# A change to a kernel

A Trainium2 kernel in raw Bass. Each change is traced through the code before it is run; then its result is given, and at the end why.

## The inputs

The reference program's inputs, by name, type and shape:

~~~text
x: float32 [8, 512, 256]
ctx_1024: float32 [8, 1024, 256]
g_xattn: float32 [1]
g_ffn: float32 [1]
L0_xattn_Wq: float32 [256, 512]
L0_xattn_Wk: float32 [256, 512]
L0_xattn_Wv: float32 [256, 512]
L0_xattn_Wo: float32 [512, 256]
L0_xattn_bo: float32 [256]
L0_ffn_router_weight: float32 [8, 256]
L0_ffn_ff_pre_act_weight: float32 [8, 1024, 256]
L0_ffn_gate_weight: float32 [8, 1024, 256]
L0_ffn_ff_post_act_weight: float32 [8, 256, 1024]
~~~

## The kernel

This version passes the check below. Parts that the changes do not touch are left out, as marked.

~~~python
from contextlib import ExitStack
import concourse.bass as bass
from concourse import mybir
from concourse.bass import ds
F32 = mybir.dt.float32
F32R = mybir.dt.float32r
BF16 = mybir.dt.bfloat16
I32 = mybir.dt.int32
U32 = mybir.dt.uint32
ALU = mybir.AluOpType
ACT = mybir.ActivationFunctionType
AX = mybir.AxisListType
P = 128
B, N, D = 8, 512, 256
M = 1024
H, DH = 8, 64
INNER = H * DH
T = B * N
KC = D // P
QT = N // P
KT = M // P
UNITS = H * QT
PAIRS = H // 2
SCALE = DH ** -0.5
LN_EPS = 1e-5
E = 8
GROUPS = P // E
GT = T // GROUPS
FF = 1024
FC = FF // P
EPS = 1.1920929e-07
CAPACITY = (T * 2 * 5 + 4 * E - 1) // (4 * E)
WEIGHT_BITS = 30
CHUNK = 256
ST = CHUNK // P
MOST_CHUNKS = 2 * T // CHUNK + 2 * E
PAD = 2 * CHUNK
ROWS = T + PAD
RW = D + 4
JOBS = {
    0: [("k", 1, 0), ("q", 1, 0)], 2: [("k", 1, 1), ("v", 0, 3)], 4: [("w", 1, 0), ("w", 1, 1)],
    6: [("w", 1, 2), ("w", 1, 3)], 8: [("v", 1, 0), ("q", 2, 0)], 10: [("v", 1, 1), ("k", 2, 0)],
    12: [("k", 2, 1), ("v", 1, 2)], 14: [("v", 1, 3), ("h", 0, 0)], 15: [("h", 1, 0)],
    16: [("q", 3, 0)], 17: [("l", 0, 0)], 18: [("k", 3, 0), ("k", 3, 1)],
    20: [("w", 0, 0), ("w", 0, 1)], 22: [("w", 0, 2), ("w", 0, 3)], 24: [("x", 0, 0), ("x", 1, 0)],
    25: [("r", 0, 0)], 26: [("q", 0, 0), ("v", 0, 0)], 28: [("v", 0, 1), ("k", 0, 0)],
    30: [("k", 0, 1), ("v", 0, 2)],
}
LN_STEPS = 6
GATE_STEPS = 27
RANK_STEPS = 5
CONSTS = 16
NEXT_FROM = 24
END_STEPS = 27
class Body:
    def __init__(self, b, prev, own, nxt, offset, before):
        self.b, self.prev, self.own, self.nxt, self.before = b, prev, own, nxt, before
        self.offset = offset
        self.steps, place = [], offset
        for u in range(UNITS if own or nxt else END_STEPS):
            mine = []
            if u % 2 == 1 and (prev if u < 5 else own):
                mine.append(("o", ((u - 5) % UNITS) // 2, 0))
            for job in JOBS.get(u, []):
                if job[0] in "hlr" or job[:2] == ("w", 1):
                    wanted = prev
# ... lines 67 to 75 left out
        self.where = {job: c for step in self.steps for job, c in step}
    def results(self, u):
        if u > 0:
            return self.steps[u - 1]
        return [(job, c - RING) for job, c in self.before.steps[-1]] if self.before else []
    def of(self, b):
        return Body(b, self.prev, self.own, self.nxt, self.offset, self.before)
    def place(self, job):
        if job[0] != "x" and (job[1] > 0 or job == ("v", 0, 3)):
            return self.where[job]
        return self.before.where[job] - RING
RING = Body(1, True, True, True, 0, None).end
START = Body(-1, False, False, True, RING, None)
FIRST = Body(0, False, True, True, START.end - RING, START)
MIDDLE = Body(1, True, True, True, FIRST.end - RING, None)
MIDDLE.before = MIDDLE
LAST = Body(B - 1, True, True, False, MIDDLE.end - RING, MIDDLE)
END = Body(B, True, False, False, LAST.end - RING, LAST)
assert RING % 2 == 0 and MIDDLE.end - RING == FIRST.end - RING
def at(b, per_batch, n):
    return b * per_batch + n
def until(eng, sem, value):
    if not isinstance(value, int) or value > 0:
        eng.wait_ge(sem, value)
def build(nc, x, ctx_t, g_attn, g_ffn, wq, wk, wv, wo, bo, rw_t, w1_t, wg_t, w2_t, out):
    lists = nc.dram_tensor("lists", (E * ROWS, RW), F32, kind="Internal").ap()
    weights_of = nc.dram_tensor("weights_of", (E * ROWS, 1), F32, kind="Internal").ap()
    with ExitStack() as ctx:
        def sem(name):
            return ctx.enter_context(nc.semaphore(name))
        def tile(where, name, shape, dt=F32):
            return where.enter_context(nc.sbuf_tensor(name, shape, dt))
        ident = tile(ctx, "ident", [P, P])
# ... lines 109 to 115 left out
        attn = ExitStack()
        wq_h = tile(attn, "wq_h", [P, KC, INNER], F32R)
# ... lines 118 to 121 left out
        wv_l = tile(attn, "wv_l", [P, KC, INNER], F32R)
        wo_h = tile(attn, "wo_h", [P, H, D], F32R)
        wo_l = tile(attn, "wo_l", [P, H, D], F32R)
        k_st = tile(attn, "k_st", [P, 2, 2, M], F32R)
        q_h = tile(attn, "q_h", [P, 2, 2, N], F32R)
        q_l = tile(attn, "q_l", [P, 2, 2, N], F32R)
        ctx_raw = tile(attn, "ctx_raw", [P, KC, M // 2])
        h_flat = ctx_raw[:, :, :].rearrange("p c m -> p (c m)")
        h_t = h_flat.rearrange("p (q c t) -> p q c t", c=KC, t=P)
# ... lines 131 to 137 left out
        xt_h = tile(attn, "xt_h", [P, KC, N], F32R)
        xt_l = tile(attn, "xt_l", [P, KC, N], F32R)
        v_hl = tile(attn, "v_hl", [P, KT, H, P], F32R)
        probs = tile(attn, "probs", [P, 2, M])
        pt_h = tile(attn, "pt_h", [P, 2, KT, 2 * P], F32R)
        pt_l = tile(attn, "pt_l", [P, 2, KT, 2 * P], F32R)
        ot_h = tile(attn, "ot_h", [P, H // 2, N], F32R)
        ot_l = tile(attn, "ot_l", [P, H // 2, N], F32R)
        neg_max = tile(attn, "neg_max", [P, 2])
        row_sum = tile(attn, "row_sum", [P, 2])
        row_rec = tile(attn, "row_rec", [P, 2])
        earlier = tile(attn, "earlier", [P, P], BF16)
        ones = tile(attn, "ones", [P, P], BF16)
        chosen = tile(attn, "chosen", [P, QT, E], BF16)
# ... lines 152 to 197 left out
        scores = banks.enter_context(nc.psum_tensor("scores", [P, 2, M], F32))
        turned = banks.enter_context(nc.psum_tensor("turned", [P, KT, P], F32))
        ring = banks.enter_context(nc.psum_tensor("ring", [P, 2, 512], F32))
        banks.close()
        banks = ExitStack()
        ffn1 = banks.enter_context(nc.psum_tensor("ffn1", [P, 4, 2, CHUNK], F32))
        e_turned = banks.enter_context(nc.psum_tensor("e_turned", [P, KC, CHUNK], F32))
        ffn2 = banks.enter_context(nc.psum_tensor("ffn2", [P, ST, 512], F32))
        misc = banks.enter_context(nc.psum_tensor("misc", [P, 512], F32))
# ... lines 207 to 213 left out
        waited = sem("waited")
# ... lines 215 to 220 left out
        scores_done = sem("scores_done")
        neg_done = sem("neg_done")
        exp_done = sem("exp_done")
        rec_done = sem("rec_done")
# ... lines 225 to 227 left out
        pt_lo = sem("pt_lo")
        filled = sem("filled")
        drained = [sem("drained0"), sem("drained1")]
# ... lines 231 to 282 left out
        def alone(eng):
            eng.sem_inc(waited, 1)
        def wait_filled(eng, body, c):
            eng.wait_ge(filled, at(body.b, RING, c + 1))
        def wait_drained(eng, body, c):
            until(eng, drained[c % 2], at(body.b, RING // 2, c // 2 + 1))
        def wait_all_drained(eng, body, places):
            for bank in range(2):
                of_bank = [c for c in places if c % 2 == bank]
                if of_bank:
                    wait_drained(eng, body, max(of_bank))
        def batches(eng, run):
            run(START)
            run(FIRST)
            with eng.Fori(1, B - 1) as b:
                run(MIDDLE.of(b))
            run(LAST)
            run(END)
        def wait_hi(eng, kind, b, n):
            eng.wait_ge(hi_done[kind], at(b, hi_events[kind], n + 1))
        def of_batch(body, job, u):
            kind, i, j = job
            b = body.b
            if kind == "o":
                return (b - 1 if u < 5 else b), i
            if u >= NEXT_FROM:
                b = b + 1
            return b, {"q": i, "k": 2 * i + j, "v": 4 * i + j, "x": i}[kind]
        def load_w(eng, i, e):
            w = (w1_t, wg_t, w2_t)[i]
            k = w.shape[0] // E
            eng.dma_start(w_raw[i][:, :].rearrange("p (c n) -> p c n", c=k // P),
                          w[ds(e * k, k), :].rearrange("(c p) n -> p c n", p=P))\
                .then_inc(w_loaded[i], 16)
# ... lines 317 to 325 left out
        def _(sp):
            def load_x(b, dst, s):
                sp.dma_start(dst[:, :, :], x[ds(b * N, N), :].rearrange("(q p) d -> p q d", p=P))\
                    .then_inc(s, 16)
            def load_ctx(b, half):
                src = ctx_t[ds(b * D, D), half * (M // 2):(half + 1) * (M // 2)]
                sp.dma_start(ctx_raw[:, :, :], src.rearrange("(c p) m -> p c m", p=P))\
                    .then_inc(ctx_loaded, 16)
            def store_sum(b):
                sp.dma_start(out[ds(b * N, N), :].rearrange("(q p) d -> p q d", p=P), x_sum[:, :, :])\
                    .then_inc(sum_stored, 16)
# ... lines 337 to 364 left out
            def run(body):
                b = body.b
                if body is START:
                    start()
                    return
                if body.nxt:
                    wait_filled(sp, body, body.place(("v", 0, 0)))
                    alone(sp)
                    load_x(b + 1, x_in, x_loaded)
                if body.prev:
                    wait_drained(sp, body, body.where[("w", 1, 3)])
                    alone(sp)
                    store_sum(b - 1)
                if body.prev:
                    sp.wait_ge(sum_stored, at(b, 16, 0))
                    alone(sp)
                    sp.wait_ge(normed[1], at(b, QT, 0))
                    alone(sp)
                else:
                    load_wo()
                if body.own:
                    load_x(b, x_sum, sum_loaded)
                if body.nxt:
                    sp.wait_ge(ctx_split, at(b, 2, 2))
                    alone(sp)
                    if body.prev:
                        wait_filled(sp, body, body.where[("l", 0, 0)])
                        alone(sp)
                    load_ctx(b + 1, 0)
                    sp.wait_ge(ctx_split, at(b, 2, 3))
                    alone(sp)
                    load_ctx(b + 1, 1)
                elif body.own:
                    wait_filled(sp, body, body.where[("k", 3, 1)])
                    alone(sp)
                    for i in range(3):
                        load_w(sp, i, 0)
# ... lines 402 to 408 left out
            def load_rows(row):
                sp.dma_start(e_rows[:, :, :],
                             lists[ds(row, CHUNK), :].rearrange("(q p) c -> p q c", p=P))\
                    .then_inc(rows_loaded, 16)
# ... lines 413 to 443 left out
        def _(pool):
            def const(ins):
                ins.then_inc(consts, 1)
# ... lines 447 to 503 left out
            def power(which, b):
                pool.wait_ge(var_done[which], at(b, 1, 1))
                nc.gpsimd.tensor_tensor(norm[:, which, 1, :], norm[:, which, 0, :], minus_half[:, :],
                                        ALU.pow).then_inc(pow_done[which], 1)
# ... lines 508 to 522 left out
            def run(body):
                b = body.b
                for u in range(len(body.steps)):
                    if body.own if u > 1 else body.prev:
                        k = u % 2
                        pool.wait_ge(rec_done, at(b, UNITS, u - 1))
                        alone(pool)
                        nc.gpsimd.tensor_scalar(probs[:, k, :], probs[:, k, :], row_rec[:, k:k + 1],
                                                1.0, ALU.mult, ALU.mult).then_inc(scaled, 1)
                    if body is FIRST and u == 3:
                        more_consts()
                    if body is END and u == 13:
                        make_pads()
                    if body.prev:
                        if u == 9:
                            power(1, b - 1)
                        if u == 12:
                            pool.wait_ge(first_pads, 16 * E)
                            normalise(1, b - 1, x_sum, rows)
                        if body.own and 27 <= u < 27 + QT:
                            for k in range(2):
                                scatter(b - 1, 2 * (u - 27) + k)
                        if u == UNITS - 1:
                            pool.wait_ge(listed, at(b - 1, 16 * 2 * QT, 16 * 2 * QT))
                            alone(pool)
                    if body.own and u == 15:
                        pool.wait_ge(sum_loaded, at(b, 16, 16))
                        pool.wait_ge(bias_done, 1)
                        nc.gpsimd.tensor_tensor(
                            x_sum[:, :, :], x_sum[:, :, :],
                            bias_o[:, :].unsqueeze(1).to_broadcast([P, QT, D]), ALU.add)\
                            .then_inc(biased, 1)
                    if body.nxt:
                        if u == 14:
                            power(0, b + 1)
                        if u == 17:
                            normalise(0, b + 1, x_in, x_in)
                        if u == 20:
                            if body.own:
                                wait_filled(pool, body, body.where[("k", 3, 1)])
                            split_ctx(b + 1, 0)
                        if u == 23:
                            split_ctx(b + 1, 1)
                if body is END:
                    for i in range(2 * QT):
                        scatter(b - 1, i)
# ... lines 569 to 628 left out
            for parity in range(2):
                expert(E - 2 + parity, parity, parity == 0)
        def passes(out_, st, mv, start, stop):
            (sh, sl), (mh, ml) = st, mv
            nc.tensor.matmul(out_, sh, mh, start=start, stop=False)
            nc.tensor.matmul(out_, sh, ml, start=False, stop=False)
            return nc.tensor.matmul(out_, sl, mh, start=False, stop=stop)
        @block.tensor
        def _(pe):
            pe.sem_inc(e_turned_done, 1)
            pe.sem_inc(ffn1_done, 1)
            pe.sem_inc(ffn2_done, 1)
            def make_scores(body, u):
                b, h, q = body.b, u // QT, u % QT
                buf, ab = (h // 2) % 2, h % 2
                if u % (2 * QT) == 0:
                    wait_all_drained(pe, body, [body.place(("q", h // 2, 0))] +
                                     [body.place(("k", h // 2, keys)) for keys in range(2)])
                until(pe, exp_done, at(b, UNITS, u - 1))
                for part in (q_h, q_l):
                    for half in range(2):
                        cols = slice(half * 512, (half + 1) * 512)
                        last = nc.tensor.matmul(scores[:, u % 2, cols],
                                                part[:, buf, ab, q * P:(q + 1) * P],
                                                k_st[:, buf, ab, cols],
                                                start=part is q_h, stop=part is q_l)
                last.then_inc(scores_done, 1)
            def turn(body, n):
                pe.wait_ge(scaled, at(body.b, UNITS, n + 1))
                for j in range(2):
                    until(pe, pt_lo, at(body.b, 2 * UNITS, 2 * n - 1 + j))
                    for kt in range(4 * j, 4 * j + 4):
                        last = nc.tensor.transpose(turned[:, kt, :],
                                                   probs[:, n % 2, kt * P:(kt + 1) * P], ident[:, :])
                    last.then_inc(turned_done, 1)
            def wait_for_job(body, u, what):
                kind, i, j = what
                b = body.b
                reads = []
                if kind == "o":
                    m = i - 2 * H if u < 5 else i
                    pe.wait_ge(pt_lo, at(b, 2 * UNITS, 4 * m + 4))
                    if i % H == 0:
                        reads = [body.place(("v", i // H, keys)) for keys in range(4)]
                if kind == "w":
                    if body is FIRST and j == 0:
                        pe.wait_ge(weights_split, 5)
                    reads = [body.where[("o", H * i + H - 2 + j // 2, 0)]]
                if kind == "x":
                    pe.wait_ge(normed[0], at(b + 1, QT, QT))
                if what in (("v", 0, 0), ("k", 0, 1)):
                    pe.wait_ge(ctx_split, at(b + 1, 2, 1 + j))
                    if body is START and kind == "v":
                        pe.wait_ge(weights_split, 3)
                if kind == "q" and i == 0:
                    reads = [body.where[("x", 0, 0)], body.where[("x", 1, 0)]]
                    if body is START:
                        pe.wait_ge(weights_split, 1)
                if kind == "h":
                    pe.wait_ge(normed[1], at(b - 1, QT, 2 * i + 2))
                if kind == "l":
                    reads = [body.where[("h", 0, 0)], body.where[("h", 1, 0)]]
                if kind == "r":
                    pe.wait_ge(chosen_done, at(b - 1, 1, 1))
                return reads
            def do_job(what, bank):
# ... lines 695 to 742 left out
                        last = nc.tensor.matmul(bank[:, QT * E:(QT + 1) * E], ones[:, :],
                                                chosen[:, q, :], start=q == 0, stop=q == QT - 1)
                if kind == "o":
                    h, m = i // 2, i % 2
                    for kt in range(KT):
                        for part in (pt_h, pt_l):
                            last = nc.tensor.matmul(bank[:, 0:2 * P], v_hl[:, kt, h, :],
                                                    part[:, m, kt, :],
                                                    start=kt == 0 and part is pt_h,
                                                    stop=kt == KT - 1 and part is pt_l)
                last.then_inc(filled, 1)
            def run(body):
                for u, jobs in enumerate(body.steps):
                    if body.own:
                        make_scores(body, u)
                    for what, c in jobs:
                        reads = wait_for_job(body, u, what)
                        wait_all_drained(pe, body, reads + [c - 2])
                        do_job(what, ring[:, c % 2, :])
                    if body.prev if u < 2 else body.own:
                        turn(body, u - 2)
# ... lines 764 to 835 left out
        def _(act):
            act.sem_inc(y_done[0], 1)
            def hi(dst, src):
                return nc.scalar.activation(dst, src, ACT.Copy)
            def split_raw(i, raw, dst, loads):
                act.wait_ge(raw_loaded[i], 16 * loads)
                hi(dst, raw).then_inc(raw_hi, 1)
            def drain(body, u, what, c):
                kind, i, j = what
                if kind in "lrw":
                    return
                bank = ring[:, c % 2, :]
                wait_filled(act, body, c)
                if kind == "h":
                    hi(h_flat[:, i * 512:(i + 1) * 512], bank)\
                        .then_inc(drained[c % 2], 1)
                    return
                if kind == "q":
                    for ab in range(2):
                        for half in range(2):
                            last = nc.scalar.activation(q_h[half * DH:(half + 1) * DH, i % 2, ab, :],
                                                        bank[ab * DH:(ab + 1) * DH, :], ACT.Copy,
                                                        scale=SCALE)
                if kind == "k":
                    for ab in range(2):
                        head = slice(ab * DH, (ab + 1) * DH)
                        last = hi(k_st[head, i % 2, ab, j * 512:(j + 1) * 512], bank[head, :])
                if kind == "v":
                    last = hi(v_hl[:, 2 * j:2 * j + 2, 4 * i:4 * i + 4, 0:DH],
                              bank.rearrange("p (t h d) -> p t h d", t=2, d=DH))
                if kind == "o":
                    toks = slice((i % 2) * 2 * P, (i % 2 + 1) * 2 * P)
                    last = hi(ot_h[:, (i // 2) % 4, toks], bank[:, 0:2 * P])
                if kind == "x":
                    last = hi(xt_h[:, i, :], bank)
                last.then_inc(hi_done[kind], 1)
            def run(body):
                b = body.b
                for u in range(len(body.steps)):
                    jobs = body.results(u)
                    for what, c in jobs[:1]:
                        drain(body, u - 1, what, c)
                    if body.prev if u < 3 else body.own:
                        n = u - 3
                        toks = slice((n % 2) * P, (n % 2 + 1) * P)
                        for j in range(2):
                            act.wait_ge(turned_done, at(b, 2 * UNITS, 2 * n + j + 1))
                            keys = slice(4 * j, 4 * j + 4)
                            hi(pt_h[:, (n // 2) % 2, keys, toks], turned[:, keys, :])\
                                .then_inc(pt_hi, 1)
                    if body.prev and u == 19:
                        wait_drained(act, body, body.where[("l", 0, 0)])
                        nc.scalar.activation(gate[:, 1, :, :], gate[:, 0, :, :], ACT.Exp)\
                            .then_inc(gate_exp, 1)
                    for what, c in jobs[1:]:
                        drain(body, u - 1, what, c)
                    if body is END and u == 8:
                        wait_filled(act, body, body.where[("w", 1, 3)])
                        for i in range(3):
                            act.wait_ge(w_loaded[i], 16)
                            hi(w_h[0][i][:, :], w_raw[i][:, :]).then_inc(w_first_hi, 1)
                    if body is START and u in (19, 25):
                        flat = x_sum[:, :, :].rearrange("p q d -> p (q d)")
                        parts = (wq_h, probs[:, 0, :]), (wk_h, probs[:, 1, :]), (wv_h, flat)
                        for i in ((0,) if u == 19 else (1, 2)):
                            dst, raw = parts[i]
                            split_raw(i, raw, dst[:, :, :].rearrange("p c n -> p (c n)"), 1)
                    if body is FIRST and u in (5, 8):
                        half = (u - 5) // 3
                        split_raw(3 + half, x_sum[:, :, :], wo_h[:, half * 4:half * 4 + 4, :], 2)
                    if body.own if u > 0 else body.prev:
                        k = (u - 1) % 2
                        act.wait_ge(neg_done, at(b, UNITS, u))
                        nc.scalar.activation(probs[:, k, :], scores[:, k, :], ACT.Exp,
                                             bias=neg_max[:, k:k + 1],
                                             accum_out=row_sum[:, k:k + 1])\
                            .then_inc(exp_done, 1)
            act.wait_ge(small_loaded, 64)
            nc.scalar.activation(tanh_g[:, :], tanh_g[:, :], ACT.Tanh).then_inc(tanh_done, 1)
            batches(act, run)
            act.wait_ge(pads_ready, 3)
            pad_lists(act, 1)
            act.wait_ge(fw_done, 1)
            for e in range(E):
                act.dma_start(weights_of[e * ROWS:e * ROWS + T, :]
                              .rearrange("(c k) o -> c (k o)", k=GT),
                              by_expert[e * GROUPS:(e + 1) * GROUPS, :]).then_inc(fw_stored, 16)
            def finish(n):
                act.wait_ge(weight_here, n * (16 * ST))
                act.wait_ge(ffn2_done, n * ST)
                act.wait_ge(added, n * (16 * ST))
                nc.scalar.activation(y[:, 0, :], ffn2[:, 0, 0:D], ACT.Copy,
                                     scale=y_weight[:, 0:1]).then_inc(y_done[0], 1)
# ... lines 929 to 951 left out
        def _(v):
# ... lines 953 to 955 left out
            def lo(dst, src, hi_part):
                return nc.vector.tensor_tensor(dst, src, hi_part.bitcast(F32), ALU.subtract)
            def split_raw(i, raw, dst, hi_part):
                v.wait_ge(raw_hi, i + 1)
                lo(dst, raw, hi_part).then_inc(weights_split, 1)
            def layer(which, b, src, part):
                var, y0, w0, w1, scale, shift = (norm[:, which, k, :] for k in range(6))
                def after(n):
                    v.wait_ge(ln_seq[which], at(b, LN_STEPS, n))
# ... lines 965 to 994 left out
                def step(ins):
                    ins.then_inc(gate_seq, 1)
                def wide(t):
                    return t.unsqueeze(2).to_broadcast([P, QT, E])
                def twice(t):
                    return t.unsqueeze(1).to_broadcast([P, 2, QT])
# ... lines 1001 to 1063 left out
                def after(n):
                    v.wait_ge(rank_seq, at(b, RANK_STEPS, n))
# ... lines 1066 to 1085 left out
            def drain(body, u, what, c):
                kind, i, j = what
                bank = ring[:, c % 2, :]
                if kind == "h":
                    return
                if kind == "r":
                    place_rows(body, c)
                    return
                if kind == "l":
                    logits = bank[:, 0:QT * E].rearrange("p (q e) -> p q e", e=E)
                    wait_filled(v, body, c)
                    nc.vector.reduce_max(gate1[:, 2, :], logits, AX.X).then_inc(gate_seq, 1)
                    v.wait_ge(gate_seq, at(body.b - 1, GATE_STEPS, 1))
                    nc.vector.tensor_tensor(gate[:, 0, :, :], logits,
                                            gate1[:, 2, :].unsqueeze(2).to_broadcast([P, QT, E]),
                                            ALU.subtract).then_inc(drained[c % 2], 1)
                    return
                if kind == "w":
                    if i == 0:
                        v.wait_ge(biased, at(body.b, 1, 1))
                        v.wait_ge(tanh_done, 1)
                    if i == 1:
                        v.wait_ge(neg_done, at(body.b, UNITS, 0))
                    wait_filled(v, body, c)
                    part = x_sum[:, j, :]
                    nc.vector.scalar_tensor_tensor(part, bank[:, 0:D], tanh_g[:, 0:1], part,
                                                   ALU.mult, ALU.add).then_inc(drained[c % 2], 1)
                    return
                b, n = of_batch(body, what, u)
                wait_hi(v, kind, b, n)
                if kind == "q":
                    for ab in range(2):
                        for half in range(2):
                            head = slice(ab * DH, (ab + 1) * DH)
                            last = nc.vector.scalar_tensor_tensor(
                                q_l[half * DH:(half + 1) * DH, i % 2, ab, :], bank[head, :], SCALE,
                                q_h[head, i % 2, ab, :].bitcast(F32), ALU.mult, ALU.subtract)
                if kind == "k":
                    for ab in range(2):
                        head, other = slice(ab * DH, (ab + 1) * DH), slice((1 - ab) * DH, (2 - ab) * DH)
                        keys = slice(j * 512, (j + 1) * 512)
                        last = lo(k_st[other, i % 2, ab, keys], bank[head, :],
                                  k_st[head, i % 2, ab, keys])
                if kind == "v":
                    part = v_hl[:, 2 * j:2 * j + 2, 4 * i:4 * i + 4, :]
                    last = lo(part[:, :, :, DH:P], bank.rearrange("p (t h d) -> p t h d", t=2, d=DH),
                              part[:, :, :, 0:DH])
                if kind == "o":
                    toks = slice((i % 2) * 2 * P, (i % 2 + 1) * 2 * P)
                    last = lo(ot_l[:, (i // 2) % 4, toks], bank[:, 0:2 * P],
                              ot_h[:, (i // 2) % 4, toks])
                if kind == "x":
                    last = lo(xt_l[:, i, :], bank, xt_h[:, i, :])
                last.then_inc(drained[c % 2], 1)
            def low_turned(b, n, j):
                keys, toks = slice(4 * j, 4 * j + 4), slice((n % 2) * P, (n % 2 + 1) * P)
                v.wait_ge(pt_hi, at(b, 2 * UNITS, 2 * n + j + 1))
                lo(pt_l[:, (n // 2) % 2, keys, toks], turned[:, keys, :],
                   pt_h[:, (n // 2) % 2, keys, toks]).then_inc(pt_lo, 1)
            def between(body, u, gap):
                b = body.b
                if body.prev:
                    n = {(6, 4): 0, (8, 0): 1, (8, 4): 2, (9, 0): 3, (10, 0): 4, (10, 4): 5, (11, 0): 6,
                         (11, 4): 7}.get((u, gap))
                    if n is not None:
                        if n in (0, 1):
                            wait_drained(v, body, body.where[("w", 1, 2 * n + 1)])
                        layer(1, b - 1, x_sum, n)
                    n = 2 + (u - 19) * 4 + gap - 1
                    if u >= 19 and gap > 0 and n <= GATE_STEPS:
                        route(b - 1, n)
                if body.nxt:
                    n = {(12, 4): 0, (13, 0): 1, (13, 4): 2, (14, 0): 3, (15, 0): 4, (15, 4): 5,
                         (16, 0): 6, (16, 4): 7}.get((u, gap))
                    if n is not None:
                        if n == 0:
                            v.wait_ge(x_loaded, at(b + 1, 16, 16))
                        layer(0, b + 1, x_in, n)
            def run(body):
                b = body.b
                for u in range(len(body.steps)):
                    k = u % 2
                    if body is START and u in (19, 26):
                        flat = x_sum[:, :, :].rearrange("p q d -> p (q d)")
                        parts = ((wq_l, wq_h, probs[:, 0, :]), (wk_l, wk_h, probs[:, 1, :]),
                                 (wv_l, wv_h, flat))
                        for i in ((0,) if u == 19 else (1, 2)):
                            dst, hp, raw = parts[i]
                            split_raw(i, raw, dst[:, :, :].rearrange("p c n -> p (c n)"),
                                      hp[:, :, :].rearrange("p c n -> p (c n)"))
                    if body is START and u == 30:
                        v.wait_ge(tanh_done, 1)
                        nc.vector.tensor_scalar(bias_o[:, :], bias_o[:, :], tanh_g[:, 0:1], None,
                                                ALU.mult).then_inc(bias_done, 1)
                    if body is FIRST and u in (5, 8):
                        half = (u - 5) // 3
                        part = slice(half * 4, half * 4 + 4)
                        split_raw(3 + half, x_sum[:, :, :], wo_l[:, part, :], wo_h[:, part, :])
                    jobs = body.results(u)
                    for what, c in jobs[:1]:
                        drain(body, u - 1, what, c)
                    turns = body.prev if u < 3 else body.own
                    if turns:
                        low_turned(b, u - 3, 0)
                    between(body, u, 0)
                    if turns:
                        low_turned(b, u - 3, 1)
                    between(body, u, 1)
                    if body.own:
                        v.wait_ge(scores_done, at(b, UNITS, u + 1))
                        nc.vector.tensor_reduce(neg_max[:, k:k + 1],
                                                scores[:, k, :].rearrange("p (a c) -> p a c", a=2),
                                                AX.XY, ALU.max, negate=True).then_inc(neg_done, 1)
                    for what, c in jobs[1:]:
                        drain(body, u - 1, what, c)
                    between(body, u, 2)
                    between(body, u, 3)
                    if body.own if u > 0 else body.prev:
                        v.wait_ge(exp_done, at(b, UNITS, u))
                        nc.vector.reciprocal(row_rec[:, 1 - k:2 - k], row_sum[:, 1 - k:2 - k])\
                            .then_inc(rec_done, 1)
                    between(body, u, 4)
                    if body is END and u == 12:
                        for i in range(3):
                            v.wait_ge(w_first_hi, i + 1)
                            lo(w_l[0][i][:, :], w_raw[i][:, :], w_h[0][i][:, :]).then_inc(w_split, 1)
            v.wait_ge(consts, CONSTS)
            batches(v, run)
            def own(ins):
                ins.then_inc(search_seq, 1)
            v.wait_ge(drained[END.where[("r", 0, 0)] % 2],
                      at(B, RING // 2, END.where[("r", 0, 0)] // 2 + 1))
            own(nc.vector.tensor_tensor(table_f[:, 0, :], list_end[:, :], expert_row[:, :],
# ... lines 1219 to 1249 left out
                def after(n):
                    v.wait_ge(search_bits, i * 5 + n)
                def step(ins):
                    ins.then_inc(search_bits, 1)
# ... lines 1254 to 1298 left out
            def finish(n):
                v.wait_ge(weight_here, n * (16 * ST))
                v.wait_ge(ffn2_done, n * ST + 1)
                v.wait_ge(added, n * (16 * ST))
                nc.vector.tensor_scalar(y[:, 1, :], ffn2[:, 1, 0:D], y_weight[:, 1:2], None,
                                        ALU.mult).then_inc(y_done[1], 1)
            def see_tokens(loaded):
                v.wait_ge(rows_loaded, loaded)
                nc.vector.tensor_copy(next_token[:, :], e_rows[:, :, D]).then_inc(token_seen, 1)
            def low_rows(n):
                v.wait_ge(et_hi, n)
                lo(et_l[:, :, :], e_turned[:, :, :], et_h[:, :, :]).then_inc(et_lo, 1)
# ... lines 1311 to 1344 left out
def kernel(x, ctx_1024, g_xattn, g_ffn, L0_xattn_Wq, L0_xattn_Wk, L0_xattn_Wv, L0_xattn_Wo,
# ... lines 1346 to 1350 left out
    def flat(a, rows):
        return np.ascontiguousarray(np.asarray(a)).reshape(rows, -1)
    def turned(a):
        return np.swapaxes(np.asarray(a), -1, -2)
# ... lines 1355 to 1366 left out
    args = {name: nc.dram_tensor(name, a.shape, mybir.dt.from_np(a.dtype), kind="ExternalInput").ap()
            for name, a in arrays.items()}
    out = nc.dram_tensor("out", (ROWS, D), F32, kind="ExternalOutput").ap()
# ... lines 1370 to 1373 left out
~~~

## The check

Each version is built for the chip and then run in the instruction-level simulator with its race detector on. The run must end, and the outputs must be finite and agree with the reference within bounds. A version can fail by a data race, a semaphore race, a deadlock, NaN or inf, wrong values, a read of memory that it has not written, or a refusal by the build. The simulator fills memory that was never written with NaN and refuses most reads of bytes that still belong to an earlier tile.

## Change 1, to the kernel above

~~~diff
--- before.py
+++ after.py
@@ -38,13 +38,14 @@
 ROWS = T + PAD
 RW = D + 4
 JOBS = {
-    0: [("k", 1, 0), ("q", 1, 0)], 2: [("k", 1, 1), ("v", 0, 3)], 4: [("w", 1, 0), ("w", 1, 1)],
-    6: [("w", 1, 2), ("w", 1, 3)], 8: [("v", 1, 0), ("q", 2, 0)], 10: [("v", 1, 1), ("k", 2, 0)],
-    12: [("k", 2, 1), ("v", 1, 2)], 14: [("v", 1, 3), ("h", 0, 0)], 15: [("h", 1, 0)],
-    16: [("q", 3, 0)], 17: [("l", 0, 0)], 18: [("k", 3, 0), ("k", 3, 1)],
-    20: [("w", 0, 0), ("w", 0, 1)], 22: [("w", 0, 2), ("w", 0, 3)], 24: [("x", 0, 0), ("x", 1, 0)],
-    25: [("r", 0, 0)], 26: [("q", 0, 0), ("v", 0, 0)], 28: [("v", 0, 1), ("k", 0, 0)],
-    30: [("k", 0, 1), ("v", 0, 2)],
+    0: [("k", 1, 0)], 1: [("q", 1, 0), ("v", 0, 3)], 3: [("k", 1, 1)], 4: [("w", 1, 0)],
+    5: [("w", 1, 1), ("w", 1, 2)], 7: [("w", 1, 3)], 8: [("v", 1, 0)],
+    9: [("q", 2, 0), ("k", 2, 0)], 11: [("k", 2, 1)], 12: [("v", 1, 1)],
+    13: [("v", 1, 2), ("v", 1, 3)], 15: [("h", 0, 0), ("h", 1, 0)], 16: [("k", 3, 0)],
+    17: [("l", 0, 0), ("k", 3, 1)], 19: [("q", 3, 0)], 20: [("w", 0, 0)],
+    21: [("w", 0, 1), ("w", 0, 2)], 23: [("w", 0, 3)], 24: [("x", 0, 0), ("x", 1, 0)],
+    25: [("r", 0, 0), ("q", 0, 0)], 27: [("v", 0, 0)], 28: [("k", 0, 0)],
+    29: [("k", 0, 1), ("v", 0, 1)], 31: [("v", 0, 2)],
 }
 LN_STEPS = 6
 GATE_STEPS = 27
@@ -59,8 +60,8 @@
         self.steps, place = [], offset
         for u in range(UNITS if own or nxt else END_STEPS):
             mine = []
-            if u % 2 == 1 and (prev if u < 5 else own):
-                mine.append(("o", ((u - 5) % UNITS) // 2, 0))
+            if u % 4 >= 2 and (prev if u < 5 else own):
+                mine.append(("o", ((u - 6) // 4 * 2 + u % 4 - 2) % (2 * H), 0))
             for job in JOBS.get(u, []):
                 if job[0] in "hlr" or job[:2] == ("w", 1):
                     wanted = prev
@@ -122,9 +123,10 @@
         wv_l = tile(attn, "wv_l", [P, KC, INNER], F32R)
         wo_h = tile(attn, "wo_h", [P, H, D], F32R)
         wo_l = tile(attn, "wo_l", [P, H, D], F32R)
-        k_st = tile(attn, "k_st", [P, 2, 2, M], F32R)
-        q_h = tile(attn, "q_h", [P, 2, 2, N], F32R)
-        q_l = tile(attn, "q_l", [P, 2, 2, N], F32R)
+        k_h = tile(attn, "k_h", [P, 2, M], F32R)
+        k_l = tile(attn, "k_l", [P, 2, M], F32R)
+        q_h = tile(attn, "q_h", [P, 2, N], F32R)
+        q_l = tile(attn, "q_l", [P, 2, N], F32R)
         ctx_raw = tile(attn, "ctx_raw", [P, KC, M // 2])
         h_flat = ctx_raw[:, :, :].rearrange("p c m -> p (c m)")
         h_t = h_flat.rearrange("p (q c t) -> p q c t", c=KC, t=P)
@@ -138,14 +140,14 @@
         xt_h = tile(attn, "xt_h", [P, KC, N], F32R)
         xt_l = tile(attn, "xt_l", [P, KC, N], F32R)
         v_hl = tile(attn, "v_hl", [P, KT, H, P], F32R)
-        probs = tile(attn, "probs", [P, 2, M])
+        probs = tile(attn, "probs", [P, 4, M])
         pt_h = tile(attn, "pt_h", [P, 2, KT, 2 * P], F32R)
         pt_l = tile(attn, "pt_l", [P, 2, KT, 2 * P], F32R)
         ot_h = tile(attn, "ot_h", [P, H // 2, N], F32R)
         ot_l = tile(attn, "ot_l", [P, H // 2, N], F32R)
-        neg_max = tile(attn, "neg_max", [P, 2])
-        row_sum = tile(attn, "row_sum", [P, 2])
-        row_rec = tile(attn, "row_rec", [P, 2])
+        neg_max = tile(attn, "neg_max", [P, 4])
+        row_sum = tile(attn, "row_sum", [P, 4])
+        row_rec = tile(attn, "row_rec", [P, 4])
         earlier = tile(attn, "earlier", [P, P], BF16)
         ones = tile(attn, "ones", [P, P], BF16)
         chosen = tile(attn, "chosen", [P, QT, E], BF16)
@@ -524,8 +526,9 @@
                 b = body.b
                 for u in range(len(body.steps)):
                     if body.own if u > 1 else body.prev:
-                        k = u % 2
-                        pool.wait_ge(rec_done, at(b, UNITS, u - 1))
+                        n = u - 2
+                        k = n % 4
+                        pool.wait_ge(rec_done, at(b, UNITS // 2, n // 2 + 1))
                         alone(pool)
                         nc.gpsimd.tensor_scalar(probs[:, k, :], probs[:, k, :], row_rec[:, k:k + 1],
                                                 1.0, ALU.mult, ALU.mult).then_inc(scaled, 1)
@@ -639,27 +642,28 @@
             pe.sem_inc(ffn1_done, 1)
             pe.sem_inc(ffn2_done, 1)
             def make_scores(body, u):
-                b, h, q = body.b, u // QT, u % QT
-                buf, ab = (h // 2) % 2, h % 2
-                if u % (2 * QT) == 0:
-                    wait_all_drained(pe, body, [body.place(("q", h // 2, 0))] +
-                                     [body.place(("k", h // 2, keys)) for keys in range(2)])
-                until(pe, exp_done, at(b, UNITS, u - 1))
-                for part in (q_h, q_l):
+                b, pair, q = body.b, u // (2 * QT), u // 2 % QT
+                buf, toks = pair % 2, slice(q * P, (q + 1) * P)
+                if q == 0:
+                    wait_all_drained(pe, body, [body.place(("q", pair, 0))] +
+                                     [body.place(("k", pair, keys)) for keys in range(2)])
+                until(pe, exp_done, at(b, UNITS, u))
+                for n, (st, mv) in enumerate(((q_h, k_h), (q_h, k_l), (q_l, k_h))):
                     for half in range(2):
                         cols = slice(half * 512, (half + 1) * 512)
-                        last = nc.tensor.matmul(scores[:, u % 2, cols],
-                                                part[:, buf, ab, q * P:(q + 1) * P],
-                                                k_st[:, buf, ab, cols],
-                                                start=part is q_h, stop=part is q_l)
-                last.then_inc(scores_done, 1)
+                        for ab in range(2):
+                            head = slice(ab * DH, (ab + 1) * DH)
+                            last = nc.tensor.matmul(scores[:, ab, cols], st[head, buf, toks],
+                                                    mv[head, buf, cols], start=n == 0, stop=n == 2)
+                            if n == 2 and half == 1:
+                                last.then_inc(scores_done, 1)
             def turn(body, n):
                 pe.wait_ge(scaled, at(body.b, UNITS, n + 1))
                 for j in range(2):
                     until(pe, pt_lo, at(body.b, 2 * UNITS, 2 * n - 1 + j))
                     for kt in range(4 * j, 4 * j + 4):
                         last = nc.tensor.transpose(turned[:, kt, :],
-                                                   probs[:, n % 2, kt * P:(kt + 1) * P], ident[:, :])
+                                                   probs[:, n % 4, kt * P:(kt + 1) * P], ident[:, :])
                     last.then_inc(turned_done, 1)
             def wait_for_job(body, u, what):
                 kind, i, j = what
@@ -667,13 +671,14 @@
                 reads = []
                 if kind == "o":
                     m = i - 2 * H if u < 5 else i
-                    pe.wait_ge(pt_lo, at(b, 2 * UNITS, 4 * m + 4))
+                    pe.wait_ge(pt_lo, at(b, 2 * UNITS, 2 * (m // 2 * 4 + 3 + m % 2)))
                     if i % H == 0:
                         reads = [body.place(("v", i // H, keys)) for keys in range(4)]
                 if kind == "w":
                     if body is FIRST and j == 0:
                         pe.wait_ge(weights_split, 5)
-                    reads = [body.where[("o", H * i + H - 2 + j // 2, 0)]]
+                    o = ("o", H * i + H // 2 + 1 + j // 2 * 2, 0)
+                    reads = [body.before.where[o] - RING if i == 1 and j < 2 else body.where[o]]
                 if kind == "x":
                     pe.wait_ge(normed[0], at(b + 1, QT, QT))
                 if what in (("v", 0, 0), ("k", 0, 1)):
@@ -743,17 +748,17 @@
                         last = nc.tensor.matmul(bank[:, QT * E:(QT + 1) * E], ones[:, :],
                                                 chosen[:, q, :], start=q == 0, stop=q == QT - 1)
                 if kind == "o":
-                    h, m = i // 2, i % 2
+                    h, ab = i // 4 * 2 + i % 2, i % 2
                     for kt in range(KT):
                         for part in (pt_h, pt_l):
                             last = nc.tensor.matmul(bank[:, 0:2 * P], v_hl[:, kt, h, :],
-                                                    part[:, m, kt, :],
+                                                    part[:, ab, kt, :],
                                                     start=kt == 0 and part is pt_h,
                                                     stop=kt == KT - 1 and part is pt_l)
                 last.then_inc(filled, 1)
             def run(body):
                 for u, jobs in enumerate(body.steps):
-                    if body.own:
+                    if body.own and u % 2 == 0:
                         make_scores(body, u)
                     for what, c in jobs:
                         reads = wait_for_job(body, u, what)
@@ -851,21 +856,15 @@
                         .then_inc(drained[c % 2], 1)
                     return
                 if kind == "q":
-                    for ab in range(2):
-                        for half in range(2):
-                            last = nc.scalar.activation(q_h[half * DH:(half + 1) * DH, i % 2, ab, :],
-                                                        bank[ab * DH:(ab + 1) * DH, :], ACT.Copy,
-                                                        scale=SCALE)
+                    last = nc.scalar.activation(q_h[:, i % 2, :], bank, ACT.Copy, scale=SCALE)
                 if kind == "k":
-                    for ab in range(2):
-                        head = slice(ab * DH, (ab + 1) * DH)
-                        last = hi(k_st[head, i % 2, ab, j * 512:(j + 1) * 512], bank[head, :])
+                    last = hi(k_h[:, i % 2, j * 512:(j + 1) * 512], bank)
                 if kind == "v":
                     last = hi(v_hl[:, 2 * j:2 * j + 2, 4 * i:4 * i + 4, 0:DH],
                               bank.rearrange("p (t h d) -> p t h d", t=2, d=DH))
                 if kind == "o":
-                    toks = slice((i % 2) * 2 * P, (i % 2 + 1) * 2 * P)
-                    last = hi(ot_h[:, (i // 2) % 4, toks], bank[:, 0:2 * P])
+                    h, m = i // 4 * 2 + i % 2, i // 2 % 2
+                    last = hi(ot_h[:, h % 4, m * 2 * P:(m + 1) * 2 * P], bank[:, 0:2 * P])
                 if kind == "x":
                     last = hi(xt_h[:, i, :], bank)
                 last.then_inc(hi_done[kind], 1)
@@ -877,11 +876,11 @@
                         drain(body, u - 1, what, c)
                     if body.prev if u < 3 else body.own:
                         n = u - 3
-                        toks = slice((n % 2) * P, (n % 2 + 1) * P)
+                        toks = slice((n // 2 % 2) * P, (n // 2 % 2 + 1) * P)
                         for j in range(2):
                             act.wait_ge(turned_done, at(b, 2 * UNITS, 2 * n + j + 1))
                             keys = slice(4 * j, 4 * j + 4)
-                            hi(pt_h[:, (n // 2) % 2, keys, toks], turned[:, keys, :])\
+                            hi(pt_h[:, n % 2, keys, toks], turned[:, keys, :])\
                                 .then_inc(pt_hi, 1)
                     if body.prev and u == 19:
                         wait_drained(act, body, body.where[("l", 0, 0)])
@@ -903,13 +902,14 @@
                     if body is FIRST and u in (5, 8):
                         half = (u - 5) // 3
                         split_raw(3 + half, x_sum[:, :, :], wo_h[:, half * 4:half * 4 + 4, :], 2)
-                    if body.own if u > 0 else body.prev:
-                        k = (u - 1) % 2
-                        act.wait_ge(neg_done, at(b, UNITS, u))
-                        nc.scalar.activation(probs[:, k, :], scores[:, k, :], ACT.Exp,
-                                             bias=neg_max[:, k:k + 1],
-                                             accum_out=row_sum[:, k:k + 1])\
-                            .then_inc(exp_done, 1)
+                    if body.own and u % 2 == 1:
+                        for n in (u - 1, u):
+                            k = n % 4
+                            act.wait_ge(neg_done, at(b, UNITS, n + 1))
+                            nc.scalar.activation(probs[:, k, :], scores[:, n % 2, :], ACT.Exp,
+                                                 bias=neg_max[:, k:k + 1],
+                                                 accum_out=row_sum[:, k:k + 1])\
+                                .then_inc(exp_done, 1)
             act.wait_ge(small_loaded, 64)
             nc.scalar.activation(tanh_g[:, :], tanh_g[:, :], ACT.Tanh).then_inc(tanh_done, 1)
             batches(act, run)
@@ -1114,38 +1114,32 @@
                 b, n = of_batch(body, what, u)
                 wait_hi(v, kind, b, n)
                 if kind == "q":
-                    for ab in range(2):
-                        for half in range(2):
-                            head = slice(ab * DH, (ab + 1) * DH)
-                            last = nc.vector.scalar_tensor_tensor(
-                                q_l[half * DH:(half + 1) * DH, i % 2, ab, :], bank[head, :], SCALE,
-                                q_h[head, i % 2, ab, :].bitcast(F32), ALU.mult, ALU.subtract)
+                    last = nc.vector.scalar_tensor_tensor(
+                        q_l[:, i % 2, :], bank, SCALE, q_h[:, i % 2, :].bitcast(F32),
+                        ALU.mult, ALU.subtract)
                 if kind == "k":
-                    for ab in range(2):
-                        head, other = slice(ab * DH, (ab + 1) * DH), slice((1 - ab) * DH, (2 - ab) * DH)
-                        keys = slice(j * 512, (j + 1) * 512)
-                        last = lo(k_st[other, i % 2, ab, keys], bank[head, :],
-                                  k_st[head, i % 2, ab, keys])
+                    keys = slice(j * 512, (j + 1) * 512)
+                    last = lo(k_l[:, i % 2, keys], bank, k_h[:, i % 2, keys])
                 if kind == "v":
                     part = v_hl[:, 2 * j:2 * j + 2, 4 * i:4 * i + 4, :]
                     last = lo(part[:, :, :, DH:P], bank.rearrange("p (t h d) -> p t h d", t=2, d=DH),
                               part[:, :, :, 0:DH])
                 if kind == "o":
-                    toks = slice((i % 2) * 2 * P, (i % 2 + 1) * 2 * P)
-                    last = lo(ot_l[:, (i // 2) % 4, toks], bank[:, 0:2 * P],
-                              ot_h[:, (i // 2) % 4, toks])
+                    h, m = i // 4 * 2 + i % 2, i // 2 % 2
+                    toks = slice(m * 2 * P, (m + 1) * 2 * P)
+                    last = lo(ot_l[:, h % 4, toks], bank[:, 0:2 * P], ot_h[:, h % 4, toks])
                 if kind == "x":
                     last = lo(xt_l[:, i, :], bank, xt_h[:, i, :])
                 last.then_inc(drained[c % 2], 1)
             def low_turned(b, n, j):
-                keys, toks = slice(4 * j, 4 * j + 4), slice((n % 2) * P, (n % 2 + 1) * P)
+                keys, toks = slice(4 * j, 4 * j + 4), slice((n // 2 % 2) * P, (n // 2 % 2 + 1) * P)
                 v.wait_ge(pt_hi, at(b, 2 * UNITS, 2 * n + j + 1))
-                lo(pt_l[:, (n // 2) % 2, keys, toks], turned[:, keys, :],
-                   pt_h[:, (n // 2) % 2, keys, toks]).then_inc(pt_lo, 1)
+                lo(pt_l[:, n % 2, keys, toks], turned[:, keys, :],
+                   pt_h[:, n % 2, keys, toks]).then_inc(pt_lo, 1)
             def between(body, u, gap):
                 b = body.b
                 if body.prev:
-                    n = {(6, 4): 0, (8, 0): 1, (8, 4): 2, (9, 0): 3, (10, 0): 4, (10, 4): 5, (11, 0): 6,
+                    n = {(6, 4): 0, (8, 4): 1, (9, 0): 2, (9, 3): 3, (10, 4): 4, (11, 0): 5, (11, 2): 6,
                          (11, 4): 7}.get((u, gap))
                     if n is not None:
                         if n in (0, 1):
@@ -1164,7 +1158,6 @@
             def run(body):
                 b = body.b
                 for u in range(len(body.steps)):
-                    k = u % 2
                     if body is START and u in (19, 26):
                         flat = x_sum[:, :, :].rearrange("p q d -> p (q d)")
                         parts = ((wq_l, wq_h, probs[:, 0, :]), (wk_l, wk_h, probs[:, 1, :]),
@@ -1191,18 +1184,22 @@
                     if turns:
                         low_turned(b, u - 3, 1)
                     between(body, u, 1)
-                    if body.own:
-                        v.wait_ge(scores_done, at(b, UNITS, u + 1))
-                        nc.vector.tensor_reduce(neg_max[:, k:k + 1],
-                                                scores[:, k, :].rearrange("p (a c) -> p a c", a=2),
-                                                AX.XY, ALU.max, negate=True).then_inc(neg_done, 1)
+                    if body.own and u % 2 == 0:
+                        for n in (u, u + 1):
+                            k = n % 4
+                            v.wait_ge(scores_done, at(b, UNITS, n + 1))
+                            nc.vector.tensor_reduce(
+                                neg_max[:, k:k + 1],
+                                scores[:, n % 2, :].rearrange("p (a c) -> p a c", a=2),
+                                AX.XY, ALU.max, negate=True).then_inc(neg_done, 1)
                     for what, c in jobs[1:]:
                         drain(body, u - 1, what, c)
                     between(body, u, 2)
                     between(body, u, 3)
-                    if body.own if u > 0 else body.prev:
-                        v.wait_ge(exp_done, at(b, UNITS, u))
-                        nc.vector.reciprocal(row_rec[:, 1 - k:2 - k], row_sum[:, 1 - k:2 - k])\
+                    if body.own and u % 2 == 1:
+                        k = (u - 1) % 4
+                        v.wait_ge(exp_done, at(b, UNITS, u + 1))
+                        nc.vector.reciprocal(row_rec[:, k:k + 2], row_sum[:, k:k + 2])\
                             .then_inc(rec_done, 1)
                     between(body, u, 4)
                     if body is END and u == 12:
~~~

### Trace

1. Hunks in order.
 - `JOBS`: moves most ring jobs. Notably q(3,0) goes from step 16 to 19 and k(3,1) from 18 to 17.
 - `Body`: "o" jobs now run at `u % 4 >= 2`.
 - Tiles: `k_st` (16 KiB) becomes `k_h`+`k_l` (8+8). `q_h`, `q_l` go from 8 to 4 KiB each. `probs` goes from 8 to 16 KiB. The statistics go from 2 to 4 columns.
 - Pool: `k = n % 4`, and `rec_done` counts 16 per batch.
 - PE: `make_scores` on even u, two units with 64-row operands; `turn` uses `n % 4`; new `pt_lo` values, "w" reads and "o" head.
 - ACT/DVE: full 128-partition q/k drains, new `pt` indices, exps and reciprocal on odd u, two reduces on even u, moved `between` gaps.

2. Ring count. The new table holds 8 k, 4 q, 8 v, 8 w, 2 h, l, 2 x and r, which is 34 jobs. With 16 "o" jobs that is 50, even as before. FIRST drops 10: two o, four w1, two h, l, r. START supplies 8, so FIRST runs 8..48 and ends at -2 modulo the ring, and MIDDLE runs -2..48. The assert holds.

3. "o" order: steps 6,7,10,11,...,30,31 give i=0..13, and steps 2,3 of the next body give 14,15. For i=0 the wait is 2*(0+3+0)=6 halves, so units 0 and 2 are done. For i=1 it is 8. For i=14, m=-2 gives -2, which covers previous units 28 and 30. For i=15 it is 0, the whole previous batch. These match `pt_h[:, n % 2, ...]` with toks `n // 2 % 2`.

4. Is `pt_h` overwritten early? Unit 4 writes slot 0 at ACT step 7, after `jobs[:1]` drained o0 through `wait_filled`. Unit 5 writes at step 8, after o1. Unit 0 of the next batch writes at step 3, after o14. This takes "o" as first in its step, as the printed `mine.append` has it.

5. `probs` with four slots. ACT step u (odd) writes units u-1 and u, having waited for `turned_done` of unit u-3. The displaced units u-5 and u-4 are turned by then. `row_rec`: DVE at step u has seen `pt_hi` of u-3, which implies Pool scaled u-3. `neg_max`: `scores_done` follows `exp_done` at u. All are ordered.

6. Scores PSUM. [P,2,M] F32 is 4 banks; ab=0 uses banks 0,1 and ab=1 uses 2,3. Row tile 0-63 writes only banks 0,1 and row tile 64-127 only 2,3. The Trainium skill's PSUM page makes different row tiles in one bank a collision, and here they never share one. ab=0 increments while only bank 3 is still due, and the DVE reads banks 0,1. The operands start at partitions 0 or 64 on both sides, so they are legal.

7. Values: the three passes qh·kh, qh·kl, ql·kh are as in `passes`; `start=n == 0` falls once in each bank.

8. Reciprocal counts: 16 per batch, all inside the own body. Pool step 0 has n=-2, value at(b,16,0); step 31 has n=29, value 15. END steps 0,1 scale units 30,31 after LAST step 31. No trip lacks its increment.

9. Deadlock from three jobs in a step (step 15: o5,h0,h1)? h1 waits for o5, drained first in DVE step 16, which needs only ACT step 16 and PE step 15's earlier job. No step has four. At step 25, q needs x1, drained in DVE step 25; r needs `chosen_done` from `route`, at latest gap 2 of step 25, which needs nothing of PE step 25. No cycle.

10. Event indices. k order 28,29,0,3,9,11,16,17; q 25,1,9,19; v 27,29,31,1,8,12,13,13. All match `of_batch`; step 31 drained as u=-1 still maps to b. k01 at 29 precedes v02 at 31, so half 1 of the context is waited for.

11. "w" reads: i=0 gives o5 and o7; i=1 gives o13 (previous body, step 31) and o15 (step 3). w(0,3) at 23 reads token half 1 before o10 at 26 replaces it; w(1,3) at 7 precedes o2 at 10. Sound. Layer steps (6,4) and (8,4) follow the drains of w11 and w13.

12. Waits elsewhere that name a moved job. Pool's `split_ctx` at u=20 waits for filled k(3,1), now step 17; the context readers v(1,3) at 13 and k31 at 17 are covered. Sound.

13. In LAST, SP runs `wait_filled(sp, body, body.where[("k", 3, 1)])` and then `load_w(sp, i, 0)` into `w_raw`. Before, k31 at step 18 was the last projection of all, with q30 at 16. Now q30 runs at 19, after k31 at 17, still reading `wq_h`, `wq_l`, `xt_h`, `xt_l`. Is anything between? SP waits for nothing further, so the loads start while PE is at step 17 or 18.

14. Where does `w_raw` lie? Its declaration is left out. Sizes: each expert matrix is 256x1024 F32, 8 KiB per partition, so three are 24 KiB. `wq_h` .. `wv_l` open the `attn` stack and take 6 x 4 KiB = 24 KiB. The wait on the last projection only makes sense if the loads replace projection operands. The END copies into `w_h[0]` wait for w(1,3), the last reader of `wo`, which comes next. The fit is an inference, but two printed waits support it.

15. With that overlay, the DMA into `w_raw` writes wq bytes that q(3,0) reads at step 19, with no semaphore between them. An overlay on `xt` would race too; one on `wk`/`wv`/context only would not.

16. Space: k/q shrink by 8 KiB and `probs` grows by 8 KiB; the statistics add 24 bytes. The total cannot be formed. `xt` and `v_hl` shift down 8 KiB, and later overlays on them cannot be traced.

17. Weighing: steps 2-12 close. The one wait left behind is SP's on k(3,1). The forecast is a data race between the first expert weight load and the last q projection in LAST, resting partly on the unseen placement of `w_raw`.

Verdict before the run: it fails with a data race (chance of passing: 38 in 100).

### Result

The version failed with a data race.

~~~text
RaceCondition: Single-core race (core 0)
READ(wq_h) without proper synchronization with prior op WRITE(w1_raw) that updates w_loaded0 to 16, but this READ only waited on w_loaded0 >= 0. The prior op is SDMA packets on HWDGE queue of SP (qSPDynamicHW) engines 0,1,2,3,4,5,6,7,8,9,10,11,12,13,14,15 (#58 on engine 0).
Prior Instruction I-177 :  SP DMACopy out=[dt.float32@w1_raw_set:[[2048, 128], [1024, 2], [1, 1024]]] in=[dt.float32@w1_t_set:[[1024, 128], [131072, 2], [1, 1024]]] queue=qSPDynamicHW mode=Copy oob_is_err=True cce_op=AluOpType.bypass single_packet=False ant_dge_precooked=True  update:S[w_loaded0]+=16
Current Instruction I-4951 :  PE Matmult wait:S[drained0]>=189 out=[dt.float32@ring_set:[[1024, 128], [1, 512]]] in=[dt.float32r@xt_h_set:[[1024, 128], [1, 512]], dt.float32r@wq_h_set+384:[[1024, 128], [1, 128]]] start_tensor_calc=True stop_tensor_calc=False tile_size=(128, 128) tile_position=(0, 0) 
~~~

## Trying a fix

Steps 13 to 15 found it: I-177 is `load_w(sp, 0, 0)`, and I-4951, with `wq_h_set+384`, is q(3,0) at ring place 28 (`drained0>=189` is 175 + 14). SP must wait for that place, 379 fills, instead of k(3,1)'s 376.

~~~diff
--- before.py
+++ after.py
@@ -398,5 +398,5 @@
                     load_ctx(b + 1, 1)
                 elif body.own:
-                    wait_filled(sp, body, body.where[("k", 3, 1)])
+                    wait_filled(sp, body, body.where[("q", 3, 0)])
                     alone(sp)
                     for i in range(3):
~~~

In LAST no projection follows q(3,0), and `filled` rises in PE order, so one count covers every earlier reader too. Pool's k(3,1) wait guards context only and stays. No count, tile or job moves, and q(3,0) needs none of these loads, so no cycle appears. The risk is a second fault in END: with `k_h` to `q_l` 8 KiB smaller, the unseen expert tiles may overlay `ctx_raw` or later tiles. Chance of passing: 72 in 100.

The patched version failed with a data race.

~~~text
RaceCondition: Single-core race (core 0)
WRITE(ctx_raw) without proper synchronization with prior op WRITE(w2_l0) which is DVE instruction #1733, but this WRITE is only synchronized with DVE instructions through #1730.
Prior Instruction I-9468 : DVE TensorTensor wait:S[w_first_hi]>=3 out=[dt.float32r@w2_l0_set:[[2048, 128], [1, 2048]]] in=[dt.float32@w2_raw_set:[[2048, 128], [1, 2048]], dt.float32@w2_h0_set:[[2048, 128], [1, 2048]]] op=AluOpType.subtract  update:S[w_split]++1
Current Instruction I-7559 : ACT Activation wait:S[filled]>=397 out=[dt.float32@ctx_raw_set:[[1024, 128], [1, 512]]] in=[dt.float32@ring_set:[[1024, 128], [1, 512]], 0, 1, 0] func=ActivationFunctionType.Copy  update:S[drained0]++1
~~~

### A second try, on top of the first

The first fault is gone: the q(3,0) wait held, and a fault it hid shows. I-9468 is the DVE's `lo` into `w_l[0]` at END `u == 12`; I-7559 is ACT draining h(0,0), place -4, hence `filled>=397`, into `h_flat`, a view of `ctx_raw`. Nothing orders them, and a wait would not save the weights. The change made the k and q tiles 24 KiB instead of 32, so `ctx_raw` starts 8 KiB lower. Likely the weights fill 72 KiB: 24 of projections, 16 of `wo`, 32 of k and q. Now 64 precede `ctx_raw`, and `w2_l0` (8 KiB) runs over it. The space must be filled by tiles dead in END. `xt_h` and `xt_l` are 8 KiB, last read by q(3,0) in LAST; moving them restores the left-out tiles' places too.

~~~diff
--- before.py
+++ after.py
@@ -128,4 +128,6 @@
         q_h = tile(attn, "q_h", [P, 2, N], F32R)
         q_l = tile(attn, "q_l", [P, 2, N], F32R)
+        xt_h = tile(attn, "xt_h", [P, KC, N], F32R)
+        xt_l = tile(attn, "xt_l", [P, KC, N], F32R)
         ctx_raw = tile(attn, "ctx_raw", [P, KC, M // 2])
         h_flat = ctx_raw[:, :, :].rearrange("p c m -> p (c m)")
@@ -138,6 +140,4 @@
         ctx_h = tile(attn, "ctx_h", [P, KC, M], F32R)
         ctx_l = tile(attn, "ctx_l", [P, KC, M], F32R)
-        xt_h = tile(attn, "xt_h", [P, KC, N], F32R)
-        xt_l = tile(attn, "xt_l", [P, KC, N], F32R)
         v_hl = tile(attn, "v_hl", [P, KT, H, P], F32R)
         probs = tile(attn, "probs", [P, 4, M])
~~~

`ctx_raw` and the left-out tiles behind it return to their places in the passing kernel; `v_hl` and everything after it stay where the failing version had them, so the total is unchanged. `w2_l0` then lies on `xt`, whose last reader is far behind by END step 12. The remaining risk is a later overlay on `v_hl` or `probs`, still 8 KiB lower, but both are dead after END step 3, so a pass is likely. Chance of passing: 80 in 100.

The patched version passed the check.

With both patches the check passes and both races are gone; neither was run on a chip. They cure the faults and keep the change; SP's loads give up their overlap with q(3,0). The move alone was not tested, and its 72 KiB layout is a guess at left-out lines. "a wait would not save the weights" and "must be filled" go too far: splitting after l's last read of `h_t` could also save them.

## Why change 1 failed

Two rules decide the case. Bytes may be overwritten only by a write that is ordered after their last reader; between engines that takes a wait, direct or through other waits. Before the change SP's line met this, because q(3,0) stood in step 16, k(3,1) in step 18, and PE fills in order.

Two tiles may share bytes only while their lives do not overlap. The expert weights written during END are still needed afterwards, so they may lie only on attention tiles that have no use left when the weights are written. Before the change, k and q tiles 8 KiB larger in total likely held `ctx_raw` clear of `w2_l0`; no printed line states that need.

Both rules come from the messages and the code. The result on a chip can be wrong too: the Trainium skill's overview calls unsynced concurrent access to the same memory a real hazard. q(3,0) could use expert weights, and a drained h could replace expert weights that a later matmul needs.

The trace in hindsight. The forecast was right, and by the reported cause. Step 13 decided it: SP's wait stayed on k(3,1) while q(3,0) moved behind it.

Recounted: 34 jobs plus 16 "o" jobs give 50; FIRST runs 8 to 48; `rec_done` rises 16 per batch; the q tiles shrink by 8 KiB together and `probs` grows by 8 KiB.

Step 14 rested on the omitted declaration of `w_raw`; the first message settles that `w1_raw` overlaps `wq_h`, but does not place the other two raw tiles.

Step 16's doubt about shifted tiles was justified: with only the wait changed, the run failed on such an overlay. The step named `xt` and `v_hl`, but the tile that was hit was `ctx_raw`, which lies before them and shifts as well. In the patched version `ctx_raw` is back at its former offset, while `v_hl` still lies 8 KiB lower and passes.

To carry over. When a job table is reordered, find every wait elsewhere that names one job as a stand-in for "the last reader", and check that this job still comes last among the readers of the bytes about to be overwritten. When a tile changes size, check also which live tiles now lie under a later overlay, even if the total is unchanged.
